# A change to a kernel

A Trainium2 kernel in raw Bass. Each change is traced through the code before it is run; then its result is given, and at the end why.

## The inputs

From the reference program:

~~~python
kernel_name = 'mk_flamingo_gated_d1_seqx_r4_ce8df3'
~~~

The reference program's inputs, by name, type and shape:

~~~text
x: float32 [4, 512, 512]
ctx_1024: float32 [4, 512, 256]
g_xattn: float32 [1]
g_ffn: float32 [1]
L0_xattn_in_proj_w: float32 [512, 256]
L0_xattn_conv_w: float32 [512, 4]
L0_xattn_conv_b: float32 [512]
L0_xattn_x_proj_w: float32 [48, 512]
L0_xattn_dt_proj_w: float32 [512, 16]
L0_xattn_dt_proj_b: float32 [512]
L0_xattn_A_log: float32 [512, 16]
L0_xattn_D: float32 [512]
L0_ffn_gate_w: float32 [16, 512]
L0_ffn_w13: float32 [16, 704, 512]
L0_ffn_w2: float32 [16, 512, 352]
L0_ffn_sw13: float32 [1408, 512]
L0_ffn_sw2: float32 [512, 704]
~~~

## The kernel

This version passes the check below. Parts that the changes do not touch are left out, as marked.

~~~python
from contextlib import ExitStack
import concourse.bass as bass
from concourse import mybir
F32 = mybir.dt.float32
F32R = mybir.dt.float32r
I32 = mybir.dt.int32
U32 = mybir.dt.uint32
ALU = mybir.AluOpType
ACT = mybir.ActivationFunctionType
AX = mybir.AxisListType
P = 128
NB, L, H = 4, 512, 512
DM, DI, DS, DR, DC = 256, 512, 16, 16, 4
J = DI // P
TC = L // P
COPIED = TC // 2
KC = DM // P
E, TOPK, I = 16, 6, 352
NX = E + 2
HK = H // P
IP = 384
IK = IP // P
WCOLS = HK * 2 * I + IK * H
W2AT = HK * 2 * I
ROW = H + NX + 2
TOKENS = NB * L
TT = TOKENS // P
NS = 2 * TT
ROUTED = TOPK * TT + E
TILES = NS + ROUTED
NT = TILES + 8
NR = E * TT + 16
HALF = TT // 2
# ... lines 34 to 38 left out
PIECES = 8
# ... lines 40 to 80 left out
ACT_LAST = {19: [("rstd", "both", 0)], 23: [("norm", "epi", 0)], 26: [("high", "last", 0)], 27: [("xlt", "epi", 0), ("xlt", "epi", 1)],
# ... lines 82 to 84 left out
            59: [("szt", "own", 3), ("gate", "epi", 0)]}
DVE_LEAD = {0: [("inproj", "pre", 0), ("inproj", "pre", 1), ("inproj", "pre", 2), ("inproj", "pre", 3), ("dskm", "pre", 0), ("inproj", "next", 0), ("setup", "pre", 0), ("excess", "pre", 0), ("raise", "pre", 0), ("delta", "pre", 0), ("du", "pre", 0), ("excess", "pre", 1), ("raise", "pre", 1), ("delta", "pre", 1), ("du", "pre", 1), ("excess", "pre", 2), ("raise", "pre", 2), ("delta", "pre", 2), ("du", "pre", 2), ("excess", "pre", 3), ("raise", "pre", 3), ("delta", "pre", 3), ("du", "pre", 3), ("stats", "pre", 0)]}
DVE_FIRST = {3: [("nmr", "both", 0)], 7: [("inproj", "pre", 1)], 11: [("inproj", "pre", 2)], 15: [("inproj", "pre", 3)], 23: [("excess", "pre", 0)],
             31: [("delta", "pre", 0)], 35: [("excess", "pre", 1), ("excess", "pre", 2)], 39: [("inproj", "next", 0), ("inproj", "next", 1)],
             43: [("delta", "pre", 1), ("excess", "pre", 3)], 51: [("inproj", "next", 2), ("inproj", "next", 3), ("delta", "pre", 2)],
             55: [("delta", "pre", 3)], 59: [("stats", "pre", 0)]}
DVE_SECOND = {3: [("y", "epi", 0)], 15: [("excess", "pre", 0), ("x2", "epi", 0), ("x2", "epi", 1)], 19: [("excess", "pre", 1)],
              27: [("x2", "epi", 2), ("x2", "epi", 3), ("stats2", "epi", 0), ("inproj", "next", 0)], 31: [("nmr", "both", 0)],
              35: [("delta", "pre", 0), ("inproj", "next", 1)], 39: [("delta", "pre", 1), ("inproj", "next", 2), ("excess", "pre", 2)],
              47: [("inproj", "next", 3)], 51: [("delta", "pre", 2), ("excess", "pre", 3), ("gate", "epi", 0)], 55: [("delta", "pre", 3)],
              59: [("stats", "pre", 0)]}
DVE_THIRD = {3: [("y", "epi", 0)], 7: [("x2", "epi", 0)], 11: [("x2", "epi", 1), ("excess", "pre", 0)], 15: [("x2", "epi", 2), ("x2", "epi", 3)],
             19: [("excess", "pre", 1), ("stats2", "epi", 0)], 23: [("excess", "pre", 2), ("delta", "pre", 0)], 27: [("nmr", "both", 0)],
             35: [("gate", "late", 1), ("gate", "late", 2)], 39: [("delta", "pre", 1), ("excess", "pre", 3)],
             43: [("gate", "late", 3), ("gate", "late", 4), ("delta", "pre", 2), ("gate", "epi", 0)], 51: [("delta", "pre", 3)],
             59: [("stats", "pre", 0)]}
DVE_LAST = {3: [("y", "epi", 0)], 7: [("x2", "epi", 0)], 11: [("x2", "epi", 1)],
            15: [("x2", "epi", 2), ("x2", "epi", 3), ("stats2", "epi", 0), ("nmr", "both", 0)], 35: [("gate", "late", 1), ("gate", "late", 2)],
            43: [("gate", "late", 3), ("gate", "late", 4), ("gate", "epi", 0)]}
# ... lines 104 to 106 left out
POOL_SECOND = {3: [("x2", "epi", 0)], 11: [("x2", "epi", 1), ("x2", "epi", 2)], 15: [("x2", "epi", 3)], 27: [("delta", "pre", 0)],
               35: [("delta", "pre", 1)], 39: [("du", "pre", 0), ("delta", "pre", 2)], 43: [("du", "pre", 1)],
               51: [("delta", "pre", 3), ("du", "pre", 2)], 55: [("du", "pre", 3)]}
POOL_THIRD = {3: [("x2", "epi", 0), ("x2", "epi", 1)], 7: [("x2", "epi", 2), ("x2", "epi", 3)], 19: [("delta", "pre", 0)], 27: [("delta", "pre", 1)],
              35: [("delta", "pre", 2), ("du", "pre", 0)], 39: [("du", "pre", 1)], 43: [("delta", "pre", 3), ("du", "pre", 2)], 55: [("du", "pre", 3)]}
POOL_LAST = {3: [("x2", "epi", 0)], 7: [("x2", "epi", 1)], 11: [("x2", "epi", 2), ("x2", "epi", 3)], 33: [("low", "last", 0)], 36: [("low", "last", 1)],
             39: [("low", "last", 2)], 42: [("low", "last", 3)], 45: [("low", "last", 4)], 48: [("low", "last", 5)], 51: [("low", "last", 6)],
# ... lines 114 to 122 stand in the diff
DVE_AFTER_MUL = {0: [("rank", 2)], 1: [("x2", 2), ("x2", 3), ("stats2", 0)], 2: [("place", 1), ("match", 0)], 3: [("match", 2), ("match", 3)], 4: [("gate2", 1)],
                 5: [("gate2", 3)], 6: [("low", 4)], 7: [("low", 6)], 8: [("gate3", 0)], 9: [("gate3", 2)], 10: [("gate3", 4)], 11: [("rank", 3)],
                 12: [("place", 2)], 13: [("match", 5)], 14: [("match", 7), ("count", 0)], 15: [("experts", 0)], 16: [("experts", 1)],
                 17: [("tiles", 0)], 18: [("tiles", 1)], 19: [("fill", 0)], 21: [("low", 8)], 22: [("low", 9)], 23: [("low", 10)], 24: [("low", 11)]}
ACT_AFTER_A = {4: [("xlt", 0), ("norm", 2)], 5: [("xlt", 1), ("high", 4)], 6: [("xlt", 2)], 7: [("xlt", 3)],
               17: [("high", 8)], 18: [("high", 9)], 19: [("high", 10)], 20: [("high", 11)]}
ACT_AFTER_Y = {2: [("rstd", 0)], 3: [("norm", 0), ("norm", 1)], 4: [("norm", 3)], 5: [("high", 5)], 6: [("high", 6)], 7: [("high", 7)],
               8: [("exp", 3)], TT - 3: [("fetch", 2)]}
PE_AFTER_TURN = {4: [("xlt", 0)], 8: [("gate", 2), ("gate", 3)], 11: [("count", 1)]}
PE_AFTER_DOWN = {4: [("xlt", 1)], 5: [("xlt", 2)], 6: [("xlt", 3)], 7: [("gate", 0), ("gate", 1)]}
# ... lines 133 to 139 left out
SP_WORK = by_run(SP_LEAD, SP_FIRST, SP_SECOND, SP_THIRD, SP_LAST)
def batch_steps(work, b):
    out = []
    for at in range(DS * J):
        if b >= 0:
            out.append(("step", b, at))
        for kind, whose, i in work[b].get(at, ()):
            q = {"pre": b + 1, "next": b + 2, "epi": b - 1, "late": b - 2, "end": b - 1, "last": b, "own": b, "both": b}[whose]
            if 0 <= q < NB and not (whose in ("end", "last") and b < NB - 1):
                out.append((kind, q, i))
    return out
def bank_order():
    out = {}
    for b in range(-1, NB):
        for kind, q, i in batch_steps(PE_WORK, b):
            if kind not in ("step", "gate2", "xproj2"):
                out[kind, i, q] = len(out)
# ... lines 157 to 159 left out
def use(kind, i, q):
    return ORDER[kind, i, q] % 2, ORDER[kind, i, q] // 2
def stage_a(eng, work, handlers, between=None):
    def run(b):
        for kind, q, i in batch_steps(work, b):
            if kind in handlers:
                handlers[kind](q, i)
    run(-1)
    if between:
        between()
    for b in range(NB):
        run(b)
def mamba_moe(nc, x, ctxT, g_x, g_f, inT, convw, convb, xpT, dtwT, dtb, alog, dvec,
# ... lines 173 to 178 stand in the diff
    out_v = out.rearrange("b (c p) h -> b p c h", p=P)
    rows_v = rows_d[0:TOKENS, :].rearrange("(b c p) h -> b p c h", p=P, c=TC)
    with ExitStack() as ctx:
        def alloc(stack, name, shape, dt=F32):
            return stack.enter_context(nc.sbuf_tensor(name, shape, dt))
        def sem(name):
            return ctx.enter_context(nc.semaphore(name))
        banks = [ctx.enter_context(nc.psum_tensor(f"bank{i}", [P, 512], F32)) for i in range(8)]
        ysum, dbu, misc = banks[0:4], banks[4:6], banks[6:8]
        ident = alloc(ctx, "ident", [P, P])
        sel = alloc(ctx, "sel", [P, E, TT])
        ids = alloc(ctx, "ids", [P, NS], I32)
        lists = alloc(ctx, "lists", [P, NR], I32)
        tri = alloc(ctx, "tri", [P, P])
        ones = alloc(ctx, "ones", [P, P])
        reset = alloc(ctx, "reset", [P, E, TT])
# ... lines 195 to 200 stand in the diff
        rank = alloc(ctx, "rank", [P, E, TT])
        ranki = alloc(ctx, "ranki", [P, E, HALF], I32)
        lowi = alloc(ctx, "lowi", [P, E, HALF], I32)
        highi = alloc(ctx, "highi", [P, E, HALF], I32)
# ... lines 205 to 208 left out
        posi = alloc(ctx, "posi", [P, TT * TOPK], I32)
# ... lines 210 to 227 left out
        duT1 = alloc(mem, "duT1", [P, TC, DI])
# ... lines 229 to 231 left out
        xlT = alloc(mem, "xlT", [P, TC, HK, P])
# ... lines 233 to 244 left out
        tgf = alloc(mem, "tgf", [P, 1])
# ... lines 246 to 249 left out
        xrow = alloc(mem, "xrow", [P, 2, TC, H])
# ... lines 251 to 282 left out
        sg = alloc(ctx, "sg", [P, 2, I])
        am = alloc(ctx, "am", [P, 2, IP])
        ys = alloc(ctx, "ys", [P, 4, H])
        cc = alloc(ctx, "cc", [P, 2])
        slot = alloc(ctx, "slot", [P, NT])
        xh = alloc(ctx, "xh", [P, 2, H], F32R)
        xl = alloc(ctx, "xl", [P, 2, H], F32R)
# ... lines 290 to 292 left out
        meta = alloc(ctx, "meta", [P, 5, NT], I32)
# ... lines 294 to 315 left out
        gone = [sem("misc_gone0"), sem("misc_gone1")]
# ... lines 317 to 338 left out
        turned = sem("turned")
        dA_done = sem("dA_done")
        scanned = sem("scanned")
# ... lines 342 to 347 left out
        xadd_done = sem("xadd_done")
        bag2_done = sem("bag2_done")
        rstd2_done = sem("rstd2_done")
        norm_done = sem("norm_done")
# ... lines 352 to 357 stand in the diff
        wh_done = sem("wh_done")
        piece_high = sem("piece_high")
        wl_done = sem("wl_done")
        loaded = [sem(f"loaded{i}") for i in range(4)]
# ... lines 362 to 371 left out
        epi_gone = sem("epi_gone")
# ... lines 373 to 376 left out
        xt_turned = sem("xt_turned")
        xh_done = sem("xh_done")
        xl_done = sem("xl_done")
        cc_done = sem("cc_done")
# ... lines 381 to 395 left out
        def at_least(eng, s, v):
            if isinstance(v, int) and v <= 0:
                return
            eng.wait_ge(s, v)
        waited = {e: sem(f"waited_{e}") for e in ("sp", "act", "dve", "pe", "pool")}
        def apart(eng, s, v, who):
            at_least(eng, s, v)
            if not isinstance(v, int):
                eng.sem_inc(waited[who], 1)
        def through(t, s):
            return 16 * (t // 4 + 1) if isinstance(t, int) else 4 * t + 16 - 4 * s
        def rows_in(eng, t, s, m, who):
            if isinstance(t, int) and t < NS:
                eng.wait_ge(loaded[s], 16 * (t // 4 + 1))
            else:
                apart(eng, gathered[s], 16 * ((t - NS) // 4 + 1) if isinstance(t, int) else 16 * m + 16, who)
# ... lines 412 to 430 left out
        def _(sp):
# ... lines 432 to 436 left out
            sp.dma_start(ctxt[:], ctxT[bass.ds(0, 1)].rearrange("a (k p) t -> p (a k) t", p=P)).then_inc(ctx_in, 16)
            with nc.allow_non_contiguous_dma(reason="per-channel vectors of 512 values"):
                for dst, src in lead:
                    sp.dma_start(dst[:], src).then_inc(lead_in, 16)
                for dst, src in consts:
                    sp.dma_start(dst[:], src).then_inc(const_in, 16)
                sp.wait_ge(zero_done, 1)
                sp.dma_start(rows_d[TOKENS:TOKENS + P, :], zero[:]).then_inc(rows_stored, 16)
                sp.dma_start(list_d.rearrange("(p t) a -> p (t a)", p=P), trash_d).then_inc(blank_in, 16)
            def load(q, _):
# ... lines 447 to 449 left out
                sp.wait_ge(full[bank], m + 1)
                sp.dma_start(ctxt[:], ctxT[bass.ds(q, 1)].rearrange("a (k p) t -> p (a k) t", p=P)).then_inc(ctx_in, 16)
            def xrow_(q, _):
# ... lines 453 to 455 left out
                sp.dma_start(xrow[:, bass.ds(q % 2, 1)].rearrange("p a c h -> p (a c) h"),
                             x_rows[bass.ds(q, 1)].rearrange("a p c h -> p (a c) h")).then_inc(xrow_in, 16)
            def xproj(q, _):
                bank, m = use("xproj", 0, q)
                apart(sp, gone[bank], m + 1, "sp")
                sp.dma_start(c_d[bass.ds(q, 1)].rearrange("a n t -> (a n) t"), xd[CP:CP + DS, :]).then_inc(cd_stored, 16)
            def c_row(b, n):
                if n == 0:
                    apart(sp, cd_stored, 16 * (b + 1), "sp")
                apart(sp, hc_done, (b * DS + n - 3) * J, "sp")
                src = c_d[bass.ds(b, 1), n, :].rearrange("a t -> (a t)")
                sp.dma_start(crow[:, n % 4, :], src.partition_broadcast(P)).then_inc(crow_in[n % 4], 16)
            def step(b, at):
                n, j = divmod(at, J)
# ... lines 470 to 475 left out
                if b == NB - 1 and n == 2:
                    sp.wait_ge(dA_done, b * DS * J)
                    sp.wait_ge(g_done, b * DS)
                    sp.wait_ge(summed, (b - 1) * DS * J + J * J)
                    fetch(0)
                if b == NB - 1 and n == DS - 1:
                    bank, m = use("szt", 3, b)
                    sp.wait_ge(full[bank], m + 1)
                    for t in range(4):
                        x_load(t)
            def x2(b, _):
                apart(sp, xadd_done, TC * (b + 1), "sp")
                sp.dma_start(out_v[bass.ds(b, 1)].rearrange("a p c h -> p (a c) h"), xrow[:, bass.ds(b % 2, 1)].rearrange("p a c h -> p (a c) h")).then_inc(base_stored, 16)
# ... lines 489 to 494 stand in the diff
            def first_rows():
                for n in range(3):
                    c_row(0, n)
                for dst, src in ((ids[:], ids_d), (tri[:], tri_d), (ones[:], ones_d),
                                 (reset[:], reset_d), (steps[:], steps_d), (tileno[:], tile_d), (iotab[:], iota_d)):
                    sp.dma_start(dst, src).then_inc(plan_in, 16)
            def fetch(e):
# ... lines 502 to 521 stand in the diff
                x_load(t)
            with sp.Fori(3, NX) as e:
                fetch(e)
            sp.wait_ge(meta_ready, 2)
            tiles = tiles_but_12(sp) + 12
            for s in range(4):
                apart(sp, added[s], 4 * tiles, "sp")
        @block.scalar
        def _(act):
# ... lines 531 to 534 left out
            def setup(*_):
                act.wait_ge(const_in, 16 * N_CONST)
                nc.scalar.activation(tgx[:], gx[:], ACT.Tanh).then_inc(setup_act, 1)
                nc.scalar.activation(tgf[:], gf[:], ACT.Tanh).then_inc(setup_act, 1)
                exp_and_ln()
                nc.scalar.activation(aneg[:], aexp[:], ACT.Exp).then_inc(setup_act, 1)
            def evacuate(stage, i, q, dst, cols, parts=P):
                bank, m = use(stage, i, q)
                apart(act, full[bank], m + 1, "act")
                nc.scalar.copy(dst, misc[bank][0:parts, 0:cols]).then_inc(gone[bank], 1)
            def rstd_(b, _):
                own = not (isinstance(b, int) and b == NB)
                before = not (isinstance(b, int) and b == 0)
# ... lines 548 to 565 left out
            def silu(q, _):
                for j in range(J):
                    bank, m = use("inproj", j, q)
                    act.wait_ge(gone[bank], m + 1)
# ... lines 570 to 581 left out
            def xproj(q, _):
# ... lines 583 to 589 left out
            def decay(q, j):
# ... lines 591 to 595 left out
                nc.scalar.activation(sw[:, j, :], of_first("dt", j, q)[:], ACT.Abs, bias=dtbias[:, j:j + 1]).then_inc(gone[bank], 1)
                act.wait_ge(gone[bank], m + 1)
# ... lines 598 to 606 left out
            def norm_chunk(b, t):
                act.wait_ge(nmr2_done, b + 1)
                act.wait_ge(rows_stored, 16 * (b + 1))
                nc.scalar.activation(rowb[:, t, 0:H], xrow[:, b % 2, t, :], ACT.Identity, bias=nmr2[:, t:t + 1],
                                     scale=rstd2[:, t:t + 1]).then_inc(norm_done, 1)
            def dut(q, j):
                bank, m = use("dut", j, q)
                apart(act, full[bank], m + 1, "act")
                nc.scalar.copy(duT[q % 2][:, :, j * P:(j + 1) * P],
                               misc[bank][:].rearrange("p (c t) -> p c t", t=P)).then_inc(gone[bank], 1)
            def szt(b, t):
                bank, m = use("szt", t, b)
                act.wait_ge(full[bank], m + 1)
                at_least(act, y_done, TC * (b - 1) + t + 1)
                nc.scalar.activation(szT[:, t, :], misc[bank][:], ACT.Copy, scale=tgx[:, 0:1]).then_inc(gone[bank], 1)
                act.sem_inc(szt_done, 1)
            def step(b, at):
                n, j = divmod(at, J)
                if j == 0:
                    scale_b(b, n)
                if b == 0 and at == 0:
                    act.wait_ge(setup_dve, 2)
                at_least(act, scanned, (b * DS + n - 2) * J + j + 1)
                nc.scalar.activation(dA[:, 4 * (n % 2) + j, :], delta[b % 2][:, j, :],
                                     ACT.Exp, scale=aneg[:, j, n:n + 1]).then_inc(dA_done, 1)
            def scale_b(b, n):
                if n == 0:
                    bank, m = use("dut", 3, b)
                    act.wait_ge(gone[bank], m + 1)
                    at_least(act, g_done, DS * b)
                    nc.scalar.copy(btc[:], btn[:]).then_inc(btc_done, 1)
                    apart(act, btc_done, b + 1, "act")
                    bank, m = use("dut", 2, b)
                    apart(act, gone[bank], m + 1, "act")
                    apart(act, delta_done, J * (b + 1), "act")
                apart(act, turned, J * (b * DS + n - 1), "act")
                for t in range(COPIED):
                    nc.scalar.activation(gt[:, n % 2, t, :], duT[b % 2][:, t, :],
                                         ACT.Copy, scale=btc[:, t, n:n + 1])
                for t in range(COPIED, TC):
# ... lines 647 to 652 stand in the diff
                act.wait_ge(gone[bank], m + 1)
                nc.scalar.activation(ex[:], lgs[:], ACT.Exp).then_inc(exp_done, 1)
            def split_high(e, t):
                mine = WCOLS - SHARE
                apart(act, raw_in, 16 * (e + 1), "act")
                apart(act, down_done, t, "act")
                nc.scalar.copy(columns(w, (e % 2) * 2 * WCOLS, mine), wraw[:, 0:mine]).then_inc(wh_done, 1)
            def high(b, k):
# ... lines 661 to 664 left out
                at, size = k * (WCOLS // PIECES), WCOLS // PIECES
                nc.scalar.copy(w[:, at:at + size], wraw[:, at:at + size]).then_inc(*split(0, k, PIECES))
            stage_a(act, ACT_WORK, {"high": high, "setup": setup, "table": exp_and_ln, "rstd": rstd_, "inproj": inproj, "silu": silu, "siluz": siluz, "xproj": xproj, "bt": bt,
                                    "decay": decay, "softplus": softplus, "norm": norm, "dut": dut, "szt": szt, "step": step,
                                    "xlt": xlt, "gate": gate})
            def fetch(e):
# ... lines 671 to 679 stand in the diff
                nc.scalar.activation(sg[:, s, :], up_banks(t, s)[0][:, 0:I], ACT.Silu).then_inc(sg_done, 1)
            def a_high(t, s):
                act.wait_ge(am_turned, t + 1)
                at_least(act, down_done, t - 1)
                nc.scalar.copy(ah[:, s, :], banks[5][:, 0:IP]).then_inc(ah_done, 1)
            def y_out(t, slot):
                apart(act, down_done, t + 1, "act")
                if not (isinstance(t, int) and t < 4):
                    apart(act, added[slot], through(t - 4, slot), "act")
                nc.scalar.copy(ys[:, slot, :], banks[7][:]).then_inc(ys_done, 1)
            def next_weights(t):
                e = act.value_load(meta[0:1, 2, bass.ds(t, 1)], min_val=0, max_val=NX - 1)
# ... lines 692 to 697 stand in the diff
                size, base = WCOLS // EARLY, (e % 2) * 2 * WCOLS
                at = k * size
                if k == 0:
                    act.wait_ge(raw_in, 16 * (e + 1))
                    act.wait_ge(down_done, TT * (e - 1))
                nc.scalar.copy(w[:, base + at:base + at + size], wraw[:, at:at + size]).then_inc(*split(e, k, EARLY))
            def last_choice(_):
                act.wait_ge(epi_gone, TC + 1)
                nc.scalar.activation(ex[:], lgs[:], ACT.Exp).then_inc(exp_done, 1)
            def beside(work, t):
                for kind, i in work.get(t, ()):
                    if kind == "high":
                        high_piece(i // EARLY, i % EARLY)
                    elif kind == "norm":
                        norm_chunk(NB - 1, i)
                    elif kind == "xlt":
                        last_xlt(i)
                    elif kind == "rstd":
                        rstd_(NB, 0)
                    elif kind == "fetch":
# ... lines 718 to 749 left out
        def _(pool):
            def step(b, at):
# ... lines 752 to 755 left out
                pool.wait_ge(scanned, i + 1)
                at_least(pool, summed, i - 3)
                nc.gpsimd.tensor_tensor(hc[:, j, :], hs[:, j, :], crow[:, n % 4, :], ALU.mult).then_inc(hc_done, 1)
            def low(b, k):
# ... lines 760 to 764 left out
                at, size = k * (WCOLS // PIECES), WCOLS // PIECES
                ins = nc.gpsimd.tensor_tensor(w[:, WCOLS + at:WCOLS + at + size], wraw[:, at:at + size], w[:, at:at + size], ALU.subtract)
                if k == PIECES - 1:
                    ins.then_inc(wl_done, 1)
            def x2_(b, t):
                pool.wait_ge(y_done, TC * b + t + 1)
                nc.gpsimd.tensor_tensor(xrow[:, b % 2, t, :], y[:, t, :], xrow[:, b % 2, t, :], ALU.add).then_inc(xadd_done, 1)
            def delta_(q, j):
# ... lines 773 to 778 left out
                nc.gpsimd.tensor_tensor(dj, dj, (st1, st2)[j % 2][:], ALU.subtract).then_inc(raised, 1)
# ... lines 780 to 783 left out
                nc.gpsimd.tensor_tensor(du[:, j, :], delta[q % 2][:, j, :], u[q % 2][:, j, :], ALU.mult).then_inc(du_done, 1)
            stage_a(pool, POOL_WORK, {"step": step, "x2": x2_, "delta": delta_, "du": du_, "low": low})
            def split_low(e):
                at = (e % 2) * 2 * WCOLS
# ... lines 788 to 795 stand in the diff
            def all_added(t, k):
                for s in range(4):
                    apart(pool, added[s], through(t - 4 if s >= k else t, s) if isinstance(t, int) else 4 * t - 4 * k + (16 if s < k else 0), "pool")
            def add_plain(t, s):
                pool.wait_ge(ys_done, t + 1)
                at = P * (t % TT)
                pool.dma_start(out_rows[at:at + P, :], ys[:, s, :], accum_op=ALU.add).then_inc(added[s], 16)
            def add(t, s):
                apart(pool, ys_done, t + 1, "pool")
                apart(pool, aid_done, t + 1, "pool")
                pool.indirect_dma_start(out_rows, bass.IndirectOffsetOnAxis(ap=aid[:, s:s + 1], axis=0), ys[:, s, :], None,
                                        bounds_check=TOKENS - 1, oob_is_err=False, compute_op=ALU.add).then_inc(added[s], 16)
            def list_tokens(i):
# ... lines 809 to 813 left out
                for c in range(4 * i, 4 * i + 4):
                    chunk = c // (TC * TOPK) * TC + c % TC
                    pool.indirect_dma_start(list_d[:, :], bass.IndirectOffsetOnAxis(ap=posi[:, c:c + 1], axis=0),
                                            ids[:, chunk:chunk + 1], None).then_inc(listed, 16)
            def next_weights(t):
                e = pool.value_load(meta[0:1, 2, bass.ds(t, 1)], min_val=0, max_val=NX - 1)
                with pool.If(e > 0):
                    split_low(e)
            def expert_starts(t, k):
                first = pool.value_load(meta[0:1, 3, bass.ds(t, 1)], min_val=0, max_val=1)
                with pool.If(first > 0):
                    all_added(t, k)
            for t in range(TC):
                x2_(NB - 1, t)
            pool.wait_ge(base_stored, 16 * (NB - 1))
# ... lines 829 to 834 stand in the diff
                    all_added(t, 0)
                if t == TT - TC:
                    pool.wait_ge(base_stored, 16 * NB)
                add_plain(t, t % 4)
                if 0 <= t - LISTS_LATE < TT * TOPK // 4:
                    list_tokens(t - LISTS_LATE)
                elif t - LISTS_LATE == TT * TOPK // 4:
                    pool.wait_ge(listed, 16 * TOPK * TT)
# ... lines 843 to 845 left out
            with pool.Fori(0, groups - 2) as i:
                for k in range(4):
                    t = 4 * i + NS + k
# ... lines 849 to 860 left out
        def _(dve):
            nc.vector.memset(zero[:], 0.0).then_inc(zero_done, 1)
            nc.vector.memset(eps[:], LN_EPS)
            nc.vector.memset(one[:], 1.0).then_inc(setup_dve, 1)
            dve.wait_ge(lead_in, 16 * N_LEAD)
            def setup(*_):
# ... lines 867 to 872 stand in the diff
                                        ALU.mult).then_inc(setup_dve, 1)
            def dskm_(*_):
                dve.wait_ge(const_in, 16 * N_CONST)
                for j in range(J):
                    nc.vector.tensor_scalar(dskm[:, j, :], ident[:], dsk[:, j:j + 1], None, ALU.mult).then_inc(dskm_done, 1)
            def stats(q, _):
                apart(dve, xrow_in, 16 * (q + 1), "dve")
                if not (isinstance(q, int) and q == 0):
                    apart(dve, siluz_done, J * q, "dve")
                for c in range(TC):
                    nc.vector.bn_stats(bst[:, c, :], xrow[:, bass.ds(q % 2, 1), c, :].rearrange("p a h -> p (a h)")).then_inc(bst_done, 1)
# ... lines 884 to 887 left out
            def nmr_(b, _):
                if b > 0:
                    dve.wait_ge(rstd2_done, b)
                    at_least(dve, norm_done, TC * (b - 1))
# ... lines 892 to 897 left out
            def inproj(q, j):
                bank, m = use("inproj", j, q)
                dve.wait_ge(tap_done, J * q + j + 1)
                uj = u[q % 2][:, j, :]
                for k in (2, 1, 0):
                    late = 3 - k
                    if late > 1:
                        dve.wait_ge(conv_done, 2 * (J * q + j) + late - 1)
                    nc.vector.scalar_tensor_tensor(out=uj[:, late:L], in0=of_first("inproj", j, q)[:, 0:L - late], scalar=cw[:, j, k:k + 1],
                                                   in1=uj[:, late:L], op0=ALU.mult, op1=ALU.add).then_inc(conv_done if k else gone[bank], 1)
# ... lines 908 to 919 left out
            def raise_(q, j):
# ... lines 921 to 925 left out
                nc.vector.tensor_tensor(dj, dj, (st1, st2)[j % 2][:], ALU.subtract).then_inc(raised, 1)
# ... lines 927 to 931 left out
            def step(b, at):
# ... lines 933 to 935 left out
                dve.wait_ge(turned, i + 1)
                at_least(dve, hc_done, i - 3)
                nc.vector.tensor_tensor_scan(hs[:, j, :], dA[:, 4 * (n % 2) + j, :], dbu[j % 2][:], 0.0,
                                             ALU.mult, ALU.add).then_inc(scanned, 1)
            def y_(b, _):
# ... lines 941 to 946 left out
                dve.wait_ge(gone[bank], m + 1)
# ... lines 948 to 950 left out
            def x2_(b, t):
                dve.wait_ge(xadd_done, TC * b + t + 1)
                nc.vector.bn_stats(bst2[:, t, :], row(xrow, b, t)).then_inc(x2_done, 1)
# ... lines 954 to 958 left out
            def gate(b, part):
# ... lines 960 to 966 left out
                if part == 0:
                    bank, m = (0, 0) if last else use("gate", 0, b)
                    at = banks[6] if last else misc[bank]
# ... lines 970 to 975 left out
                    nc.vector.tensor_tensor(lgs[:], logits, mx[:].unsqueeze(2).to_broadcast([P, TC, E]),
                                            ALU.subtract).then_inc(epi_gone if last else gone[bank], 1)
# ... lines 978 to 1013 left out
            def rank_tokens(part, third):
                at, counts = part * HALF, banks[6 if part else 5]
# ... lines 1016 to 1072 left out
            def number_tiles(third):
# ... lines 1074 to 1079 left out
                chained(nc.vector.tensor_tensor(begin[:], tileno[:, 0, :], begin[:], ALU.subtract))
                chained(nc.vector.scalar_tensor_tensor(out=column[:], in0=slot[:], scalar=float(TT), in1=begin[:], op0=ALU.mult, op1=ALU.add))
                chained(nc.vector.tensor_scalar(meta[:, 4, :], column[:], float(-NS), 0.0, ALU.add, ALU.max))
            def fill_table(half):
                if half == 0:
                    chained(nc.vector.tensor_tensor(slot[:], slot[:], tileno[:, 1, :], ALU.add))
                    chained(nc.vector.tensor_scalar(meta[:, 0, :], slot[:], 1.0, None, ALU.add))
                    chained(nc.vector.tensor_copy(sloti[:], slot[:]))
                    chained(nc.vector.tensor_scalar(odd[:], sloti[:], 1, None, ALU.bitwise_and))
                    chained(nc.vector.tensor_scalar(meta[:, 1, :], odd[:], float(2 * WCOLS), None, ALU.mult))
                    return
                chained(nc.vector.memset(fresh[:, 0:1], 0.0))
                chained(nc.vector.tensor_tensor(fresh[:, 1:NT], slot[:, 1:NT], slot[:, 0:NT - 1], ALU.subtract))
                nc.vector.tensor_copy(meta[:, 3, :], fresh[:]).then_inc(meta_ready, 1)
                chained(nc.vector.scalar_tensor_tensor(out=fresh[:], in0=slot[:], scalar=float(NX - 1), in1=fresh[:],
                                                       op0=ALU.is_lt, op1=ALU.mult))
                nc.vector.scalar_tensor_tensor(out=meta[:, 2, :], in0=slot[:], scalar=1.0, in1=fresh[:],
                                               op0=ALU.add, op1=ALU.mult).then_inc(meta_ready, 1)
# ... lines 1098 to 1112 stand in the diff
                nc.vector.tensor_copy(gid[:, s4:s4 + 1], lists[:, bass.ds(ids_column(t), 1)]).then_inc(gid_done, 1)
            def add_ids(t, s4):
                apart(dve, added[s4], through(t - 4, s4), "dve")
# ... lines 1116 to 1124 stand in the diff
                at_least(dve, down_done, t - 1)
                nc.vector.tensor_tensor(al[:, s, :], banks[5][:, 0:IP], ah[:, s, :], ALU.subtract).then_inc(al_done, 1)
            def low_piece(e, k):
                size, base = WCOLS // EARLY, (e % 2) * 2 * WCOLS
                at = k * size
                split_wait(dve, e, k, EARLY)
                low = nc.vector.tensor_tensor(w[:, base + WCOLS + at:base + WCOLS + at + size], wraw[:, at:at + size],
                                              w[:, base + at:base + at + size], ALU.subtract)
                if k == EARLY - 1:
                    low.then_inc(wl_done, 1)
            def next_weights(t):
                e = dve.value_load(meta[0:1, 2, bass.ds(t, 1)], min_val=0, max_val=NX - 1)
                with dve.If(e > 0):
                    apart(dve, raw_in, 16 * (e + 1), "dve")
                    apart(dve, down_done, t, "dve")
                    nc.vector.tensor_copy(w[:, bass.ds((e % 2) * 2 * WCOLS + WCOLS - SHARE, SHARE)],
                                          wraw[:, WCOLS - SHARE:WCOLS]).then_inc(wh_done, 1)
            def beside(work, t):
                for kind, i in work.get(t, ()):
                    if kind == "x2":
                        x2_(NB - 1, i)
                    elif kind == "stats2":
                        stats2(NB - 1, i)
                    elif kind == "nmr":
                        nmr_(NB, i)
                    elif kind == "rank":
                        rank_tokens(i // 3, i % 3)
                    elif kind == "place":
                        place_tokens(i % 2)
                    elif kind == "match":
                        match_choices(i // 2, i % 2)
                    elif kind == "gate2":
                        gate(NB - 2, i)
                    elif kind == "gate3":
                        gate(NB - 1, i)
                    elif kind == "low":
                        low_piece(i // EARLY, i % EARLY)
                    elif kind == "count":
                        count_tiles(i)
                    elif kind == "experts":
                        number_experts(i)
                    elif kind == "tiles":
# ... lines 1167 to 1169 left out
            def tile(t, s4, gathers=False, adds=False, m=None):
                s = s4 % 2
                a_low(t - 1, 1 - s)
                take_weight(t + 1, (s4 + 1) % 4, m)
                if isinstance(t, int):
                    beside(DVE_AFTER_A, t)
                if isinstance(t, int) and t < NS:
                    for late in FIRST_ROWS.get(t, ()):
                        gather_ids(late, late % 4)
                elif gathers:
                    gather_ids(t + AHEAD, (s4 + 1) % 4)
                x_low(t + 1, 1 - s)
# ... lines 1182 to 1193 stand in the diff
            multiply(0, 0)
            beside(DVE_AFTER_MUL, 0)
            for t in range(1, PEELED):
                if t == NS - 3:
                    dve.wait_ge(ids_in, 16)
                    dve.sem_inc(gid_done, NS)
                    dve.sem_inc(aid_done, NS)
# ... lines 1201 to 1209 left out
            with dve.Fori(0, groups - 1) as i:
                for k in range(4):
                    t = 4 * i + NS + 3 + k
# ... lines 1213 to 1220 left out
        def _(pe):
# ... lines 1222 to 1230 left out
            def inproj(q, j):
                pe.wait_ge(ctx_in, 16 * (q + 1))
                _, done = claim("inproj", j, q, q == 0)
# ... lines 1234 to 1244 left out
            def xproj(q, _):
                bank, _ = claim("xproj", 0, q)
                project(q, bank, range(0, J // 2))
            def xproj2(q, _):
                bank, _ = use("xproj", 0, q)
                project(q, misc[bank], range(J // 2, J)).then_inc(full[bank], 1)
            def dt(q, j):
                if j == 0:
                    xb, xm = use("xproj", 0, q)
                    pe.wait_ge(gone[xb], xm + 1)
                _, done = claim("dt", j, q, q == 0)
                if q == 0:
                    pe.wait_ge(gone[use("inproj", j, 0)[0]], use("inproj", j, 0)[1] + 1)
# ... lines 1258 to 1287 left out
            def step(b, at):
# ... lines 1289 to 1299 left out
                mm.then_inc(turned, 1)
# ... lines 1301 to 1308 left out
            def xlt(b, t):
# ... lines 1310 to 1314 left out
            def gate(b, _):
                xb, xm = use("xlt", 3, b)
                pe.wait_ge(gone[xb], xm + 1)
                bank, _ = claim("gate", 0, b)
# ... lines 1319 to 1328 left out
            def count_tokens(part, counts):
                at = part * HALF
                pe.wait_ge(gate_step, GATE_STEPS * ((at + HALF) // TC))
                nc.tensor.matmul(counts[:, 0:E * HALF], tri[:], sel[:, :, at:at + HALF], start=True, stop=True)
                return nc.tensor.matmul(counts[:, E * HALF:2 * E * HALF], ones[:], sel[:, :, at:at + HALF], start=True, stop=True)
            stage_a(pe, PE_WORK, {"xproj2": xproj2, "inproj": inproj, "xproj": xproj, "bt": bt, "dt": dt, "dut": dut, "step": step,
                                 "szt": szt, "xlt": xlt, "gate": gate, "gate2": gate2})
            def last_xlt(t):
# ... lines 1337 to 1339 left out
                else:
                    pe.wait_ge(epi_gone, t)
                for k in range(HK):
                    mm = nc.tensor.transpose(banks[6][:, k * P:(k + 1) * P], rowb[:, t, k * P:(k + 1) * P], ident[:])
                mm.then_inc(epi_full, 1)
            def last_gate(t):
                pe.wait_ge(epi_gone, TC)
                for k in range(HK):
                    mm = nc.tensor.matmul(banks[6][:, t * E:(t + 1) * E], xlT[:, t, k, :], gw[:, k, :],
# ... lines 1349 to 1351 left out
            def last_count(part):
                pe.wait_ge(epi_gone, TC + 1)
                count_tokens(part, banks[6]).then_inc(counted, 1)
            def beside(work, t):
                for kind, i in work.get(t, ()):
                    if kind == "xlt":
                        last_xlt(i)
                    elif kind == "gate":
                        last_gate(i)
                    else:
# ... lines 1362 to 1369 stand in the diff
                mm.then_inc(xt_turned, 1)
            def up(t, s, chunks, off):
                gate_bank, up_bank = up_banks(t, s)
                if chunks[0] == 0:
                    pe.wait_ge(xl_done, t + 1)
                    at_least(pe, am_done, t - 1)
                for k in chunks:
                    high, low = xh[:, s, k * P:(k + 1) * P], xl[:, s, k * P:(k + 1) * P]
                    for n, (xx, ww) in enumerate(((high, 0), (high, WCOLS), (low, 0))):
                        first, last = k == 0 and n == 0, k == HK - 1 and n == 2
                        nc.tensor.matmul(gate_bank[:, 0:I], xx, columns(w, off + ww + k * 2 * I, I), start=first, stop=last)
                        mm = nc.tensor.matmul(up_bank[:, 0:I], xx, columns(w, off + ww + k * 2 * I + I, I), start=first, stop=last)
                if chunks[-1] == HK - 1:
                    mm.then_inc(up_done, 1)
            def turn_a(t, s):
                pe.wait_ge(am_done, t + 1)
                at_least(pe, al_done, t)
                if isinstance(t, int) and t == 0:
                    pe.wait_ge(counts_read, 1)
                for k in range(IK):
                    mm = nc.tensor.transpose(banks[5][:, k * P:(k + 1) * P], am[:, s, k * P:(k + 1) * P], ident[:])
                mm.then_inc(am_turned, 1)
            def down(t, s, off):
                pe.wait_ge(al_done, t + 1)
                at_least(pe, ys_done, t)
                for k in range(IK):
                    high, low = ah[:, s, k * P:(k + 1) * P], al[:, s, k * P:(k + 1) * P]
                    for n, (aa, ww) in enumerate(((high, 0), (high, WCOLS), (low, 0))):
                        mm = nc.tensor.matmul(banks[7][:], aa, columns(w, off + ww + W2AT + k * H, H),
                                              start=k == 0 and n == 0, stop=k == IK - 1 and n == 2)
                mm.then_inc(down_done, 1)
            def weights_of(t):
                needed = pe.value_load(meta[0:1, 0, bass.ds(t, 1)], min_val=1, max_val=NX)
                apart(pe, wl_done, needed, "pe")
                return pe.value_load(meta[0:1, 1, bass.ds(t, 1)], min_val=0, max_val=2 * WCOLS)
            def tile(t, s4, old, off, more=True, m=None):
                s = s4 % 2
                up(t, s, (0, 1), off)
                turn_a(t - 1, 1 - s)
# ... lines 1409 to 1426 stand in the diff
            up(0, 0, (0, 1, 2, 3), 0)
            pe.wait_ge(y_done, TC * NB)
            for t in range(1, PEELED):
                if t == TT:
                    pe.wait_ge(wl_done, 2)
                tile(t, t % 4, 2 * WCOLS * ((t - 1) // TT), 2 * WCOLS * (t // TT))
# ... lines 1433 to 1435 left out
            with pe.Fori(0, groups) as i:
                def old():
                    return pe.value_load(meta[0:1, 1, bass.ds(4 * i + PEELED - 1, 1)], min_val=0, max_val=2 * WCOLS)
# ... lines 1439 to 1443 left out
            def of_last(k):
                return pe.value_load(meta[0:1, 1, bass.ds(last - k, 1)], min_val=0, max_val=2 * WCOLS)
# ... lines 1446 to 1488 left out
~~~

## The check

Each version is built for the chip and then run in the instruction-level simulator with its race detector on. The run must end, and the outputs must be finite and agree with the reference within bounds. A version can fail by a data race, a semaphore race, a deadlock, NaN or inf, wrong values, a read of memory that it has not written, or a refusal by the build. The simulator fills memory that was never written with NaN and refuses most reads of bytes that still belong to an earlier tile. The race detector takes semaphore waits and drains, with what follows from them, as order. Queue order serves between TensorE's matmuls and transposes, except in the row-tile case below; on another engine it does not order a compute instruction's write after an earlier compute instruction's read, whatever the distance. It also counts as data races, when nothing orders them, two engines on one PSUM bank and 32-partition quadrant, reads included; two matmuls from different row tiles of one tiling mode into one bank and quadrant; and two Pool instructions in which different Q7 cores both read or both write the same 16 partitions, the cores being counted from each operand's start partition. A wait on an engine's compute instruction covers its earlier compute instructions. Most reads of SBUF or PSUM bytes last written under another tensor's name are refused, padding included.

## Change 1, to the kernel above

~~~diff
--- before.py
+++ after.py
@@ -114,9 +114,11 @@
              54: [("low", "last", 7)]}
 SP_LEAD = {0: [("load", "next", 0), ("xrow", "pre", 0), ("xproj", "pre", 0)]}
 SP_FIRST = {0: [("load", "next", 0)], 24: [("xrow", "pre", 0)], 28: [("xproj", "pre", 0)]}
-SP_SECOND = {0: [("load", "next", 0)], 8: [("xproj", "pre", 0)], 12: [("x2", "epi", 0)], 28: [("rows", "epi", 0), ("xrow", "pre", 0)]}
-SP_THIRD = {8: [("xproj", "pre", 0)], 12: [("x2", "epi", 0)], 28: [("rows", "epi", 0), ("xrow", "pre", 0)], 48: [("weights", "late", 0)]}
-SP_LAST = {12: [("x2", "epi", 0)], 24: [("rows", "epi", 0)], 36: [("weights", "late", 0)]}
+SP_SECOND = {0: [("load", "next", 0)], 8: [("xproj", "pre", 0)], 12: [("x2", "epi", 0)], 28: [("rows", "epi", 0), ("xrow", "pre", 0)], 55: [("turned",
+             "epi", 0)]}
+SP_THIRD = {8: [("xproj", "pre", 0)], 12: [("x2", "epi", 0)], 28: [("rows", "epi", 0), ("xrow", "pre", 0)], 48: [("weights", "late", 0)], 51:
+            [("turned", "epi", 0)]}
+SP_LAST = {12: [("x2", "epi", 0)], 24: [("rows", "epi", 0)], 36: [("weights", "late", 0)], 43: [("turned", "epi", 0)]}
 DVE_AFTER_A = {1: [("x2", 0), ("x2", 1)], 2: [("place", 0)], 3: [("nmr", 0), ("match", 1)], 5: [("gate2", 2)], 6: [("gate2", 4)],
                7: [("low", 5)], 8: [("low", 7)], 9: [("gate3", 1)], 10: [("gate3", 3)], 12: [("rank", 4)], 13: [("place", 3), ("match", 4)], 14: [("match", 6)],
                15: [("count", 1)], 19: [("tiles", 2)], 20: [("fill", 1)]}
@@ -173,6 +175,8 @@
               gateT, wall, ident_d, iota_d, tri_d, ones_d, reset_d, steps_d, tile_d, ids_d, trash_d, out):
     rows_d = nc.dram_tensor("token_rows", (TOKENS + P, ROW), F32, kind="Internal").ap()
     list_d = nc.dram_tensor("token_lists", (P * NR, 1), I32, kind="Internal").ap()
+    turned_d = nc.dram_tensor("token_rows_turned", (TT, P, H), F32, kind="Internal").ap()
+    turned_v = turned_d.rearrange("(b c) p m -> b p c m", c=TC)
     c_d = nc.dram_tensor("c_rows", (NB, DS, L), F32, kind="Internal").ap()
     x_rows = x.rearrange("b (c p) h -> b p c h", p=P)
     out_rows = out.rearrange("b s h -> (b s) h")
@@ -195,6 +199,7 @@
         steps = alloc(ctx, "steps", [P, TT])
         tileno = alloc(ctx, "tileno", [P, 2, NT])
         iotab = alloc(ctx, "iotab", [P, E])
+        share_w = alloc(ctx, "share_w", [P, 1])
         xt = alloc(ctx, "xt", [P, 4, ROW])
         choice = alloc(ctx, "choice", [P, TT, TOPK])
         upto = alloc(ctx, "upto", [P, E, TT])
@@ -352,6 +357,7 @@
         base_stored = sem("base_stored")
         rows_stored = sem("rows_stored")
         wts_stored = sem("wts_stored")
+        turned_stored = sem("turned_stored")
         gate_step = sem("gate_step")
         exp_done = sem("exp_done")
         raw_in = sem("raw_in")
@@ -489,6 +495,13 @@
             def rows(b, _):
                 sp.wait_ge(norm_done, TC * (b + 1))
                 sp.dma_start(rows_v[b, :, :, 0:H + 2], rowb[:]).then_inc(rows_stored, 16)
+            def turned_(b, _):
+                if b == NB - 1:
+                    sp.wait_ge(epi_gone, TC)
+                else:
+                    bank, m = use("xlt", 3, b)
+                    sp.wait_ge(gone[bank], m + 1)
+                sp.dma_start(turned_v[b], xlT[:].rearrange("p c k m -> p c (k m)")).then_inc(turned_stored, 16)
             def weights(b, _):
                 sp.wait_ge(gate_step, GATE_STEPS * (b + 1))
                 sp.dma_start(rows_v[b, :, :, H + 2:ROW], wts[:]).then_inc(wts_stored, 16)
@@ -502,20 +515,20 @@
                 at_least(sp, wl_done, e)
                 sp.dma_start(wraw[:], wall[bass.ds(e, 1)].rearrange("a p c -> p (a c)")).then_inc(raw_in, 16)
             def x_load(t):
-                sp.wait_ge(rows_stored, 16 * (t % TT // TC + 2))
+                sp.wait_ge(turned_stored, 16 * (t % TT // TC + 1))
                 if t >= 4:
-                    sp.wait_ge(xt_turned, t - 3)
-                    sp.wait_ge(cc_done, t - 3)
-                at = P * (t % TT)
-                sp.dma_start(xt[:, t % 4, 0:H + 2], rows_d[at:at + P, 0:H + 2]).then_inc(loaded[t % 4], 16)
-            stage_a(sp, SP_WORK, {"load": load, "xrow": xrow_, "xproj": xproj, "step": step, "x2": x2, "rows": rows, "weights": weights}, first_rows)
+                    sp.wait_ge(xl_done, t - 3)
+                sp.dma_start(xt[:, t % 4, 0:H], turned_d[t % TT]).then_inc(loaded[t % 4], 16)
+            stage_a(sp, SP_WORK, {"load": load, "xrow": xrow_, "xproj": xproj, "step": step, "x2": x2, "rows": rows, "turned": turned_, "weights": weights}, first_rows)
             x2(NB - 1, 0)
             for t in range(4, 10):
                 x_load(t)
             rows(NB - 1, 0)
             x_load(10)
             weights(NB - 2, 0)
-            for t in range(11, 20):
+            x_load(11)
+            turned_(NB - 1, 0)
+            for t in range(12, 20):
                 x_load(t)
             weights(NB - 1, 0)
             for t in range(20, NS):
@@ -647,6 +660,7 @@
                     g = nc.scalar.activation(bdiag[:, n % 2, t - COPIED, :], ident[:], ACT.Copy, scale=btc[:, t, n:n + 1])
                 g.then_inc(g_done, 1)
             def xlt(b, t):
+                at_least(act, turned_stored, 16 * b)
                 evacuate("xlt", t, b, xlT[:, t, :, :].rearrange("p k m -> p (k m)"), H)
             def gate(b, _):
                 bank, m = use("gate", 0, b)
@@ -671,9 +685,16 @@
                 act.wait_ge(wl_done, e)
                 act.dma_start(wraw[:], wall[bass.ds(e, 1)].rearrange("a p c -> p (a c)")).then_inc(raw_in, 16)
             def x_high(t, s):
-                act.wait_ge(xt_turned, t + 1)
+                if isinstance(t, int) and t < NS:
+                    if t == 0:
+                        act.wait_ge(turned, NB * DS * J)
+                    rows_in(act, t, t % 4, None, "act")
+                    source = xt[:, t % 4, 0:H]
+                else:
+                    act.wait_ge(xt_turned, t + 1)
+                    source = banks[4][:]
                 at_least(act, up_done, t - 1)
-                nc.scalar.copy(xh[:, s, :], banks[4][:]).then_inc(xh_done, 1)
+                nc.scalar.copy(xh[:, s, :], source).then_inc(xh_done, 1)
             def gate_up(t, s):
                 act.wait_ge(up_done, t + 1)
                 at_least(act, am_done, t - 1)
@@ -692,6 +713,7 @@
                 with act.If(e > 0):
                     split_high(e, t)
             def last_xlt(t):
+                act.wait_ge(turned_stored, 16 * (NB - 1))
                 act.wait_ge(epi_full, t + 1)
                 nc.scalar.copy(xlT[:, t, :, :].rearrange("p k m -> p (k m)"), banks[6][:]).then_inc(epi_gone, 1)
             def high_piece(e, k):
@@ -788,8 +810,11 @@
                 apart(pool, wh_done, 2 * (e + 1), "pool")
                 nc.gpsimd.tensor_tensor(columns(w, at + WCOLS, WCOLS), wraw[:], columns(w, at, WCOLS), ALU.subtract).then_inc(wl_done, 1)
             def gather(t, s):
-                apart(pool, xt_turned, t - 3, "pool")
-                apart(pool, cc_done, t - 3, "pool")
+                if isinstance(t, int) and t < NS + 4:
+                    pool.wait_ge(xl_done, t - 3)
+                else:
+                    apart(pool, xt_turned, t - 3, "pool")
+                    apart(pool, cc_done, t - 3, "pool")
                 apart(pool, gid_done, t + 1, "pool")
                 pool.indirect_dma_start(xt[:, s, :], None, rows_d[:, :],
                                         bass.IndirectOffsetOnAxis(ap=gid[:, s:s + 1], axis=0)).then_inc(gathered[s], 16)
@@ -829,6 +854,7 @@
             for t in range(NS):
                 if t == NS - 3:
                     pool.wait_ge(wts_stored, 16 * NB)
+                    pool.wait_ge(rows_stored, 16 * (NB + 1))
                 for late in FIRST_ROWS.get(t, ()):
                     gather(late, late % 4)
                 if t == TT:
@@ -867,6 +893,7 @@
                 dve.wait_ge(setup_act, 3)
                 nc.vector.tensor_scalar(aneg[:], aneg[:], -1.0, None, ALU.mult).then_inc(setup_dve, 1)
                 nc.vector.memset(wts[:], 0.0)
+                nc.vector.tensor_copy(share_w[:], tgf[:, 0:1])
                 nc.vector.memset(rowb[:, :, H:H + 2], 1.0).then_inc(setup_dve, 1)
                 dve.wait_ge(setup_dve, 3)
                 nc.vector.tensor_scalar(rowb[:, :, H:H + 2], rowb[:, :, H:H + 2], tgf[:, 0:1], None,
@@ -1098,15 +1125,15 @@
             def x_low(t, s):
                 dve.wait_ge(xh_done, t + 1)
                 at_least(dve, up_done, t - 1)
-                nc.vector.tensor_tensor(xl[:, s, :], banks[4][:], xh[:, s, :], ALU.subtract).then_inc(xl_done, 1)
+                source = xt[:, t % 4, 0:H] if isinstance(t, int) and t < NS else banks[4][:]
+                nc.vector.tensor_tensor(xl[:, s, :], source, xh[:, s, :], ALU.subtract).then_inc(xl_done, 1)
             def take_weight(t, s4, m=None):
                 if isinstance(t, int) and t < NS:
-                    e = 1 + t // TT
-                else:
-                    e = dve.value_load(meta[0:1, 0, bass.ds(t, 1)], min_val=1, max_val=NX)
+                    return
+                e = dve.value_load(meta[0:1, 0, bass.ds(t, 1)], min_val=1, max_val=NX)
                 rows_in(dve, t, s4, m, "dve")
                 at_least(dve, am_done, t - 1)
-                nc.vector.tensor_copy(cc[:, s4 % 2:s4 % 2 + 1], xt[:, s4, H - 1 + e:H + e] if isinstance(e, int) else xt[:, s4, bass.ds(H - 1 + e, 1)]).then_inc(cc_done, 1)
+                nc.vector.tensor_copy(cc[:, s4 % 2:s4 % 2 + 1], xt[:, s4, bass.ds(H - 1 + e, 1)]).then_inc(cc_done, 1)
             def ids_column(t):
                 return dve.value_load(meta[0:1, 4, bass.ds(t, 1)], min_val=0, max_val=NR - 1)
             def gather_ids(t, s4):
@@ -1116,9 +1143,13 @@
                 nc.vector.tensor_copy(aid[:, s4:s4 + 1], lists[:, bass.ds(ids_column(t), 1)]).then_inc(aid_done, 1)
             def multiply(t, s):
                 dve.wait_ge(sg_done, t + 1)
-                dve.wait_ge(cc_done, t + 1)
+                if isinstance(t, int) and t < NS:
+                    weight = share_w[:, 0:1]
+                else:
+                    dve.wait_ge(cc_done, t + 1)
+                    weight = cc[:, s:s + 1]
                 at_least(dve, am_turned, t - 1)
-                nc.vector.scalar_tensor_tensor(out=am[:, s, 0:I], in0=sg[:, s, :], scalar=cc[:, s:s + 1],
+                nc.vector.scalar_tensor_tensor(out=am[:, s, 0:I], in0=sg[:, s, :], scalar=weight,
                                                in1=up_banks(t, s)[1][:, 0:I], op0=ALU.mult, op1=ALU.mult).then_inc(am_done, 1)
             def a_low(t, s):
                 dve.wait_ge(ah_done, t + 1)
@@ -1182,12 +1213,11 @@
                 if adds:
                     add_ids(t, s4)
                 multiply(t, s)
-            take_weight(0, 0)
+            dve.sem_inc(cc_done, NS)
             x_low(0, 0)
             rank_tokens(0, 0)
             y_(NB - 1, 0)
             nc.vector.memset(am[:], 0.0).then_inc(pad_done, 1)
-            take_weight(1, 1)
             x_low(1, 1)
             dve.wait_ge(pad_done, 1)
             rank_tokens(0, 1)
@@ -1362,8 +1392,6 @@
                         last_count(i)
             def turn_x(t, s, m=None):
                 rows_in(pe, t, s, m, "pe")
-                if isinstance(t, int) and t == 0:
-                    pe.wait_ge(scanned, NB * DS * J - 1)
                 at_least(pe, xl_done, t)
                 for k in range(HK):
                     mm = nc.tensor.transpose(banks[4][:, k * P:(k + 1) * P], xt[:, s, k * P:(k + 1) * P], ident[:])
@@ -1409,18 +1437,17 @@
                 if isinstance(t, int):
                     beside(PE_AFTER_TURN, t)
                 up(t, s, (2, 3), off)
-                if more:
+                if more and not (isinstance(t, int) and t + 1 < NS):
                     turn_x(t + 1, (s4 + 1) % 4, m)
                 down(t - 1, 1 - s, old() if callable(old) else old)
             add_product(NB - 1, DS - 1, 0)
             add_product(NB - 1, DS - 1, 1)
-            turn_x(0, 0)
+            pe.sem_inc(xt_turned, NS)
             add_product(NB - 1, DS - 1, 2)
             pe.wait_ge(plan_in, 16 * N_PLAN)
             pe.wait_ge(scanned, NB * DS * J)
             count_tokens(0, banks[5]).then_inc(counted, 1)
             add_product(NB - 1, DS - 1, 3)
-            turn_x(1, 1)
             pe.wait_ge(wl_done, 1)
             pe.wait_ge(gone[0], ENDS[0])
             pe.wait_ge(gone[1], ENDS[1])
~~~

### Trace

1. Hunks in order.
 - SP_SECOND/THIRD/LAST gain ("turned","epi",0) at steps 55, 51 and 43.
 - DRAM turned_d (TT=16, P, H) and its view turned_v are added.
 - SBUF share_w [P,1] and semaphore turned_stored are added.
 - SP: turned_ stores xlT. x_load reads turned_d[t % TT], 512 columns, and waits turned_stored and xl_done.
 - ACT: xlt and last_xlt wait turned_stored. x_high reads xt for t < NS=32.
 - Pool: gather waits xl_done for t < NS+4, and a rows_stored wait appears at t = 29.
 - DVE: share_w copy, x_low source, take_weight early return, multiply scalar, cc_done += NS, two take_weight calls dropped.
 - PE: turn_x loses its scanned wait and runs only for t >= NS. xt_turned += NS.

2. Layout. xlT is [P, TC, HK, P]: for tile t, block k holds the transpose of `rowb[:, t, k * P:(k + 1) * P]`. The store `turned_v[b]` is b p c m with m = (k m), so turned_d[4b+c] is [128, 512] with columns k*128+token. That equals what turn_x put in banks[4] (`banks[4][:, k * P:(k + 1) * P]`), and `up` slices xh by k*P. The values agree, and `t % TT` reuses the rows for the second shared expert.

3. Could turned_stored be met by the wrong increments? turned_(0) waits gone for xlt 3 of batch 0. xlt of batch 1 waits turned_stored 16, and turned_(1) waits that batch's xlt 3. So DMA 1 is issued only after DMA 0 has its full 16. The same holds for 2 (32) and for 3: last_xlt waits 48 and turned_(3) waits epi_gone >= 4. The first four epi_gone increments are last_xlt's; the gate's comes after. At most one turned DMA is in flight, so each multiple of 16 names a definite DMA. A gone on xlt 3 also covers ACT's earlier xlt 0 to 2.

4. Overwrite of xlT under the store: `at_least(act, turned_stored, 16 * b)` and `act.wait_ge(turned_stored, 16 * (NB - 1))` stand before each new write. The store and PE's gate matmuls both only read.

5. Deadlock on SP? turned_(2) sits at step 43 of the last batch, where DVE has gate epi 0. PE's gate waits xlt 3 itself, so xlt 3 is due by about there; part of ACT's table and the c_row prefetch point are left out. Rows run ahead (c_row waits for hc_done n-3), giving SP slack.
 In the tail: x_load(4..9) needs xl_done up to 6, x_load(10) 7, x_load(11) 8, and x_low(7) runs in DVE tile 6. turned_(3) then waits for ACT's xlt 3 at tile 7 (ACT_AFTER_A). x_load(12) wants turned_stored 64 and xl_done 9, while tile 12 is first consumed around tile 11. rows(3) needs norm at tile 4, and weights(2) needs gate2 part 4 at tile 6. No cycle appears.

6. x_load indices: t=0..3 wait 16, 4..7 wait 32, 8..11 wait 48, 12..15 wait 64, t=16 waits 16 again, t=31 waits 64. turned_(3) is issued before x_load(12), so the 64 can be reached.

7. xt slot reuse. x_load(t) writes slot t%4 after xl_done t-3, that is x_low(t-4) complete. x_low waits `xh_done, t + 1`, so ACT's read is complete too. For t=31: xl_done 28, x_low(27). Columns H onward of xt stay unwritten until gathers bring whole rows, and take_weight now returns for t < 32, so nobody reads them before that.

8. x_high(0) earlier followed xt_turned 1, hence PE's work up to add_product 1 and scanned 255. It now waits `turned, NB * DS * J` = 256 and loaded[0] 16. If xh lies on bytes of mem such as duT1, the last readers are PE's steps, whose mm raises turned, and ACT's gt copies, which PE consumed before that. The wait closes those. The address map and the close of mem are left out, so overlap with something read later by add_product cannot be judged. x_low(0) follows xh_done 1, and the am memset comes behind it on DVE.

9. x_low reads xt without its own loaded wait; xh_done carries ACT's rows_in. Both inputs are in SBUF from partition 0, so the start quadrants match. xh and xl are rewritten after up_done t-1, unchanged.

10. share_w: tgf is complete after `dve.wait_ge(setup_act, 3)`. The copy precedes the rowb memset that brings setup_dve to 3, and `dve.wait_ge(setup_dve, 3)` covers it before any multiply. Its value tanh(g_f) equals old columns H and H+1, which were 1.0 times tgf. A [P,1] SBUF pointer scalar is legal on VectorE.

11. Preset counts. cc_done starts at 32; take_weight(32) makes 33, and multiply(32) waits 33. xt_turned starts at 32; turn_x(32) is issued in tile 31 (t+1=32 is not < NS) and gives 33, which x_high(32) waits. gather(36) waits xt_turned 33 and cc_done 33, correct. gather(32..35) waits xl_done 29..32, the last readers of those slots. xl_done 32 arrives in DVE tile 30, while y_out depends on adds four tiles back, so Pool's wait makes no cycle.

12. PE's removed wait guarded banks[4] = dbu[0], read by the scan. The first transpose into banks[4] is now turn_x(32), behind `pe.wait_ge(scanned, NB * DS * J)`; at_least(xl_done, 32) also holds. DVE and ACT no longer touch banks[4] before t=32, so no bank conflict arises.

13. The removed rows_stored waits: gathers read rows_d, and Pool now waits `rows_stored, 16 * (NB + 1)` = 80 (one zero store plus four rows) and wts_stored 64 at t = 29. DVE opens gid_done at the same tile. rowb's DMA read was formerly ordered before tiles 12 onward by the rows_stored wait; if a later tensor shares rowb's bytes, that wait no longer orders it. Those lines are left out and show no such writer.

14. Weighing: the printed handshakes close. The riskiest access is x_high(0) writing xh earlier than before, closed by `act.wait_ge(turned, NB * DS * J)`. Remaining doubt is hidden aliasing of mem (a race) after the lost waits. A pass is forecast.

Verdict before the run: it passes the check (chance of passing: 72 in 100).

### Result

The version passed the check. It also gave the right result on a Trainium2 chip.

## Why change 1 passed

A near version read memory that it had not written, or went out of bounds:

~~~text
RuntimeError: Attempt to read data for sbuf tensor duT1 (id: 46) accessed memory that's potentially conflicting with
  - xh (line 187, 
~~~

From that version to this one:

~~~diff
--- before.py
+++ after.py
@@ -687,4 +687,6 @@
             def x_high(t, s):
                 if isinstance(t, int) and t < NS:
+                    if t == 0:
+                        act.wait_ge(turned, NB * DS * J)
                     rows_in(act, t, t % 4, None, "act")
                     source = xt[:, t % 4, 0:H]
~~~

The change moves the first write of `xh`. Before it, `x_high(0)` waited `xt_turned` 1, raised by `turn_x(0)`. PE issued that after its last-batch steps and two `add_product` calls, and behind `scanned` 255. MATMULs complete in program order, so this protected the bytes.

Now `x_high(0)` reads `xt` directly, and `rows_in` waits only for `loaded[0]` 16, which says nothing about PE's last steps: `x_load(0)` follows only PE's `szt` 3 of that batch. `xh` shares bytes with `duT1`, as the message shows. The last batch is 3, and 3 % 2 selects `duT1`. The added `act.wait_ge(turned, NB * DS * J)` closes it. In each of the 4 × 16 × 4 = 256 steps the last matmul that reads `duT` carries `mm.then_inc(turned, 1)`, so 256 puts every step's reads of `duT1` before the write.

The near version differs only by lacking that wait under `if t == 0:`. Its run stopped on a read of `duT1` that met bytes now held by `xh`. The reader is not named; likely it is a matmul of one of PE's last steps. The rule is the check's: most reads of bytes last written under another tensor's name are refused. The TensorE ordering comes from the Trainium skill's page "TensorE: Matmul & The Clock Gate". The chip run gave the right result; the near version on a chip is not run.

The trace in hindsight. The forecast was right. Step 8 decided it: it asked whether `xh` lies on `duT1`, named PE's steps as last readers and closed the question with the wait for `turned` 256. Recounted: 4 × 16 × 4 = 256, and the old bound was 255. Step 8 could only suppose the overlap, since the address map is left out; the near version's message confirms it. The pass settles, in the simulator, its doubt about later `add_product` reads, step 13's doubt about a lost order, and step 5's doubt about a cycle. Steps 5, 8 and 13 rested partly on left-out lines.

To carry over. When a change lets an engine write a buffer without passing through another engine's queue, list which old tensors share those bytes and check that a remaining wait covers their last readers. A wait for the new source data alone need not cover them; here `loaded[0]` 16 does not.
